# A change to a kernel

A Trainium2 kernel in raw Bass for eight cores. Each change is traced through the code before it is run; then its result is given, and at the end why.

## The inputs

From the reference program:

~~~python
kernel_name = 'mk_seq_postln_d1_jaxref_1024_9ee564'
~~~

The reference program's inputs, by name, type and shape, before any split over the cores:

~~~text
L0_attn_x: float32 [8, 2048, 1024]
L0_attn_W_DQ: float32 [1024, 256]
L0_attn_W_UQ: float32 [256, 1024]
L0_attn_W_QR: float32 [256, 512]
L0_attn_W_DKV: float32 [1024, 256]
L0_attn_W_UK: float32 [256, 1024]
L0_attn_W_UV: float32 [256, 1024]
L0_attn_W_KR: float32 [1024, 32]
L0_attn_W_O: float32 [1024, 1024]
L0_ffn_W_fc: float32 [4096, 1024]
L0_ffn_b_fc: float32 [4096]
L0_ffn_A_fc: float32 [16, 1024]
L0_ffn_B_fc: float32 [4096, 16]
L0_ffn_W_proj: float32 [1024, 4096]
L0_ffn_b_proj: float32 [1024]
L0_ffn_A_proj: float32 [16, 4096]
L0_ffn_B_proj: float32 [1024, 16]
~~~

## The kernel

This version passes the check below. Parts that the changes do not touch are left out, as marked.

~~~python
import itertools
import math
import numpy as np
import concourse.bass as bass
import concourse.mybir as mybir
from concourse.bass_utils import run_bass_kernel_spmd
F32 = mybir.dt.float32
F16 = mybir.dt.float16
BF16 = mybir.dt.bfloat16
I8 = mybir.dt.int8
AF = mybir.ActivationFunctionType
ALU = mybir.AluOpType
AXX = mybir.AxisListType.X
S = 2048
D = 1024
H = 16
DH = 64
DHR = 32
DL = 256
DQK = DH + DHR
FF = 4096
RL = 16
MAGIC = 12582912.0
ISQ = 1.0 / math.sqrt(float(DQK))
TC = 256
NTC = S // TC
HI = math.exp(80.0 * ISQ)
LO = math.exp(-80.0 * ISQ)
NPAIR = 8
def pair_units():
    units = []
    for qb in range(4):
        for kt in range(4 * qb + 1):
            units.append((qb, [kt]))
        units += [(qb, [4 * qb + 3, 4 * qb + 1]), (qb, [4 * qb + 2])]
    return units
TILES = pair_units()
NU = len(TILES)
NG = NU * NPAIR
QB_END = [sum(1 for qb, _ in TILES if qb <= b) for b in range(4)]
LAG = 5
NPT = 8
NK = 64
def parts(u):
    qb, kts = TILES[u]
    out, o = [], 0
    for kt in kts:
        qlo = max(512 * qb, 128 * kt)
        out.append((kt, qlo, 512 * qb + 512 - qlo, o))
        o += out[-1][2]
    return out
def width(u):
    return sum(n for _, _, n, _ in parts(u))
def diagonal(u):
    qb, kts = TILES[u]
    return 128 * sum(kt >= 4 * qb for kt in kts)
CLIPS = list(itertools.accumulate(
    (diagonal(g % NU) > 0) + (width(g % NU) > diagonal(g % NU)) for g in range(NG)))
SCALE_AT = NG - 26
def block_end(n):
    return NU * (n // 4) + QB_END[n % 4] - 1
LN_AT = {block_end(n) + LAG: n for n in range(4 * NPAIR)}
EXP_AT = {g + 1: n for g, n in LN_AT.items()}
NORM_AT = {g + 2: n for g, n in LN_AT.items()}
NEXT_AT = (5, 12, 18, 29)
def score_items():
    items = []
    for c in range(NPAIR):
        for u in range(NU):
            items.append(("unit", NU * c + u, 0))
            if u in NEXT_AT and c + 1 < NPAIR:
                items.append(("next", c + 1, NEXT_AT.index(u)))
            if NU * c + u == SCALE_AT + 8:
                items.append(("scale", 0, 0))
    return items
ITEMS = score_items()
def build():
    nc = bass.Bass("TRN2", target_bir_lowering=False)
    def din(name, shape):
        return nc.dram_tensor(name, list(shape), F32, kind="ExternalInput")
# ... lines 81 to 100 left out
    out = nc.dram_tensor("out", [D, S], F32, kind="ExternalOutput")
    base = (nc.sbuf_base + 63) // 64 * 64
    def at(name, shape, dtype, off):
        size = shape[1] * mybir.dt.size(dtype)
        assert off % 32 == 0 and base + off + size <= nc.sbuf_top, name
        return nc.alloc_sbuf_tensor_at(name, list(shape), dtype, offset=base + off)
    XA = at("XA", [128, 8 * S], BF16, 0)
    def xa(i, tok, n):
        c = 4096 * (tok // 512) + 512 * i + tok % 512
        return XA[:, c:c + n]
    WQR = at("WQR", [128, 4 * H * DHR], BF16, 139776)
    WUV = at("WUV", [128, 2 * D], BF16, 143872)
    WDQ = at("WDQ", [128, 8 * DL], BF16, 147968)
    WDKV = at("WDKV", [128, 8 * DL], BF16, 152064)
    WKR = at("WKR", [128, 16 * DHR], BF16, 156160)
    RC = at("RC", [128, S], BF16, 157184)
    RDm = at("RDm", [128, S], BF16, 161280)
    RT = [at("RT%d" % i, [128, 512], BF16, 165376 + 1024 * i) for i in range(2)]
    CQ = at("CQ", [128, 2 * S], BF16, 32768)
    CKV = at("CKV", [128, 2 * S], BF16, 40960)
    QRt = at("QRt", [128, 4 * S], BF16, 49152)
    WUQ = at("WUQ", [128, 2 * D], BF16, 65536)
    WUK = at("WUK", [128, 2 * D], BF16, 69632)
    KRt = at("KRt", [32, S], BF16, 193024)
    QK = [at("QK%d" % b, [128, 4 * S], BF16, 73728 + 16384 * b) for b in range(2)]
    QH = [[QK[b][:, 2048 * i:2048 * i + 2048] for i in range(2)] for b in range(2)]
    KH = [[QK[b][:, 4096 + 2048 * i:6144 + 2048 * i] for i in range(2)] for b in range(2)]
    VP = at("VP", [128, 16 * D], BF16, 106496)
    PTB = [at("PT%d" % i, [128, 1024], BF16, 139264 + 2048 * i) for i in range(NPT)]
    RD = [at("RD%d" % i, [128, 512], F32, 155648 + 2048 * i) for i in range(2)]
    STG = at("STG", [128, 4096], F32, 176640)
    WOB = at("WOB", [128, 8 * D], BF16, 193024)
    TRI = at("TRI", [128, 512], BF16, 209408)
    ONES = at("ONES", [128, 64], BF16, 176128)
    QX = [at("QX%d" % i, [128, 1024], F32, 163840 + 4096 * i) for i in range(3)]
    XR = [at("XR%d" % i, [128, 4096], F32, 32768 + 16384 * i) for i in range(3)]
    AFT = at("AFT", [128, 1024], BF16, 81920)
    APT = at("APT", [128, 1024], BF16, 83968)
    BSF = at("BSF", [128, 1024], BF16, 86016)
    BSP = at("BSP", [128, 1024], BF16, 88064)
    RTF = at("RTF", [128, 32 * D], BF16, 90112)
    RTP = [at("RTP%d" % i, [128, 4096], BF16, o) for i, o in
           enumerate([163840, 49152, 57344, 65536, 73728, 32768, 40960, 155648])]
    YB = [at("YB%d" % i, [128, 512], BF16, 155648 + 1024 * i) for i in range(2)]
    YQ = [at("YQ%d" % i, [128, 512], BF16, 157696 + 1024 * i) for i in range(2)]
    MBC = at("MBC", [128, 512], F32, 159744)
    RSC = at("RSC", [128, 512], F32, 161792)
    UPt = at("UPt", [128, TC], BF16, 172032)
    PTMP = [at("PTMP%d" % i, [128, TC], F32, 172544 + 1024 * i) for i in range(2)]
    TSQ = [at("TSQ%d" % i, [128, TC], BF16, 174592 + 512 * i) for i in range(2)]
    UO = at("UO", [128, 512], BF16, 175616)
    UZ = [at("UZ%d" % r, [128, 512], BF16, 185856 + 1024 * r) for r in range(4)]
    HH = at("HH", [128, 32 * TC], BF16, 193024)
    OST = [at("OST%d" % i, [128, TC], F32, 176640 + 1024 * i) for i in range(4)]
    OSX = [at("OSX%d" % i, [128, TC], F32, 193024 + 1024 * i) for i in range(8)]
    MB2 = at("MB2", [128, TC], F32, 180736)
    RS2 = at("RS2", [128, TC], F32, 181760)
    MXW = at("MXW", [128, 64], F32, 210432)
    MXT = at("MXT", [1, 256], F32, 159744)
    MX1 = at("MX1", [1, 64], F32, 211328)
    MXR = at("MXR", [128, 2], F32, 211584)
    SML = at("SML", [128, 16], F32, 211616)
    ONERF = at("ONERF", [1, 128], F32, 211680)
    ONEM = at("ONEM", [128, 128], BF16, 212192)
    BFCS = at("BFCS", [128, 32], F32, 212448)
    BPRS = at("BPRS", [128, 8], F32, 212576)
    MAGC = at("MAGC", [128, 1], F32, 212608)
    BIG = nc.alloc_psum_tensor("BIG", [128, 1024], F32)
    PSD = [nc.alloc_psum_tensor("PSD%d" % i, [128, 1024], F32) for i in range(2)]
    PSB = [PSD[0][:, 0:512], PSD[0][:, 512:1024], PSD[1][:, 0:512], PSD[1][:, 512:1024]] + \
        [nc.alloc_psum_tensor("PS%d" % i, [128, 512], F32) for i in (4, 5)]
    BK = [PSB[0], PSB[1], PSB[2], PSB[3], PSB[4], PSB[5], BIG[:, 0:512], BIG[:, 512:1024]]
    OB = [PSB[4], BIG[:, 0:512]]
    DB = [PSB[5], BIG[:, 512:1024]]
    UPB = [BK[0], BK[2], BK[3], BK[1], BK[4]]
    DNB = [BK[4], BK[5], BK[1]]
    sem = nc.alloc_semaphore
# ... lines 178 to 201 left out
    s_ax = sem("s_ax")
    d_x2 = [sem("d_x2_%d" % i) for i in range(4)]
    s_mxr = sem("s_mxr")
    d_mx = sem("d_mx")
    s_mx1 = sem("s_mx1")
    s_smm = sem("s_smm")
    s_sml = sem("s_sml")
    d_wo = sem("d_wo")
    s_wom = sem("s_wom")
    s_y = sem("s_y")
    d_qw = [sem("d_qw%d" % i) for i in range(7)]
    s_q1 = sem("s_q1")
    s_q1v = sem("s_q1v")
    s_q2 = sem("s_q2")
    s_yc = sem("s_yc")
    s_sq1 = sem("s_sq1")
    s_st1 = sem("s_st1")
    s_l1 = sem("s_l1")
    s_l1n = sem("s_l1n")
    s_l1r = sem("s_l1r")
    s_sub = sem("s_sub")
    s_xt = sem("s_xt")
    d_bias = sem("d_bias")
    d_ad = sem("d_ad")
    s_um = sem("s_um")
# ... lines 227 to 244 left out
    for stage, nb in (("A", 0), ("A", 1), ("B", 0), ("A", 2), ("B", 1), ("A", 3), ("B", 2), ("B", 3)):
# ... lines 246 to 251 left out
    ON_ACT = ("kv", "q", "v")
    ON_DVE = ("kr", "qr", "qs")
    acts = list(itertools.accumulate(1 if g[0] in ON_ACT else 0 for g in groups))
    dves = list(itertools.accumulate(1 if g[0] in ON_DVE else 0 for g in groups))
    def evicted(e, j):
        kind, nb, _ = groups[j]
        if kind in ON_ACT:
            e.wait_ge(s_eva, acts[j])
        elif kind in ON_DVE:
            e.wait_ge(s_evd, dves[j])
        elif kind == "pq":
            e.wait_ge(s_qcp, nb + 1)
        else:
            e.wait_ge(s_kcp, nb + 1)
    def piece(k):
        if k < 32:
            return wFCr[128 * k:128 * k + 128, :], RTF[:, 1024 * k:1024 * k + 1024], 0
        r = (k - 32) % 4
        return (wPRr[128 * (k - 32):128 * (k - 32) + 128, :],
                RTP[(k - 32) // 4][:, 1024 * r:1024 * r + 1024], 3)
    BUF = [k % 7 if k < 28 else k % 4 for k in range(NK)]
    USE = [BUF[:k + 1].count(BUF[k]) for k in range(NK)]
    def slot_of(k):
        b = BUF[k]
        return STG[:, 1024 * b:1024 * b + 1024] if b < 4 else QX[b - 4][:, :]
    def landed(e, k):
        e.wait_ge(d_qw[BUF[k]], 16 * USE[k])
    def quant_upto(dc):
        return min(NK, 53 + 3 * dc)
    def normal_of(s):
        return (s - 10) // 8, (s - 10) % 8
    def qk_of(b, i, nb):
        return QK[b][64 * i:64 * i + 64, :].rearrange("p (k h t) -> p k h t", k=2, h=2)[
            :, :, i, 512 * nb:512 * nb + 512]
    def released(e, j):
        kind, a, nb = ITEMS[j]
        if kind == "unit":
            e.wait_ge(s_exp, a + 1)
        elif kind == "next":
            e.wait_ge(s_qcp, 4 * a + nb + 1)
            e.wait_ge(s_kcp, 4 * a + nb + 1)
        else:
            e.wait_ge(s_sml, 1)
    def heads2(t, a, b):
        return t[:, 0:1024].rearrange("p (h x) -> p h x", h=2)[:, :, a:b]
    def y2(t, dc):
        return xa(dc, TC * t, TC)
    def sp(e):
        e.dma_start(BFCS[:, :], bFC[:, :]).then_inc(d_bias, 16)
# ... lines 301 to 305 left out
        def rotary(c):
            e.wait_ge(s_qro, 13 + c // 2)
            for i, lo in ((0, 64), (1, 32)):
                h = 2 * c + i
                e.dma_start(QK[c % 2][lo:lo + 32, 2048 * i:2048 * i + 2048],
                            QRt[32 * (h % 4):32 * (h % 4) + 32,
                                2048 * (h // 4):2048 * (h // 4) + 2048]).then_inc(d_qr[c % 2], 16)
# ... lines 313 to 317 left out
        e.wait_ge(s_mxr, 2)
        e.dma_start(MXT[0:1, 0:256], MXR[:, 0:2]).then_inc(d_mx, 16)
        e.wait_ge(s_ax, 64)
        for k in range(NK):
            if USE[k] > 1:
                e.wait_ge(s_q2, k - BUF[:k][::-1].index(BUF[k]))
            e.dma_start(slot_of(k), piece(k)[0]).then_inc(d_qw[BUF[k]], 16)
        for n in range(8 * NTC):
            t, dc = n // 8, n % 8
            e.wait_ge(s_o2, n + 1)
            src = OSX[dc] if t == NTC - 1 else OST[n % 4]
            e.dma_start(out[128 * dc:128 * dc + 128, TC * t:TC * t + TC],
                        src[:, 0:TC]).then_inc(d_out[n % 4], 16)
        for i in range(4):
            e.wait_ge(d_out[i], 16 * 2 * NTC)
    def pool(e):
        def load(dst, src, done):
            e.dma_start(dst, src).then_inc(done, 16)
# ... lines 336 to 350 left out
        for ci in range(64):
            mat = wFCr if ci < 32 else wPRr
            j = ci % 32
            if ci >= 4:
                e.wait_ge(s_ax, ci - 3)
            e.dma_start(STG[:, 1024 * (ci % 4):1024 * (ci % 4) + 1024],
                        mat[128 * j:128 * j + 128, :]).then_inc(d_ax[ci % 4], 16)
            if ci >= 40 and ci % 2 == 0 and ci < 56:
                ds = (ci - 40) // 2
                if ds == 0:
                    e.wait_ge(d_kr[0], 32)
                    e.wait_ge(d_kr[1], 32)
                e.dma_start(WOB[:, 1024 * ds:1024 * ds + 1024],
                            wOr[128 * ds:128 * ds + 128, :]).then_inc(d_wo, 16)
        e.wait_ge(s_kcp, 4 * NPAIR)
        e.wait_ge(s_qcp, 4 * NPAIR)
        e.wait_ge(d_qr[1], 32 * 4)
        for i in range(12):
            nb, o = i // 4, 1024 * (i % 4)
            e.wait_ge(s_qk, NU * (NPAIR - 1) + NU * i // 13)
            e.dma_start(XR[nb][:, o:o + 1024],
                        xP[:, 4096 * nb + o:4096 * nb + o + 1024]).then_inc(d_x2[nb], 16)
        for dst, src in ((AFT, aFCp), (APT, aPRp), (BSF, bFCp), (BSP, bPRp)):
            e.wait_ge(s_qk, NG - 6)
            e.dma_start(dst[:, :], src[:, :]).then_inc(d_ad, 16)
        e.wait_ge(s_xt, 8)
        for o in range(0, 4096, 1024):
            e.dma_start(XR[0][:, o:o + 1024], xP[:, 12288 + o:13312 + o]).then_inc(d_x2[3], 16)
    def pe(e):
        for k, (kind, nb, m) in enumerate(groups):
# ... lines 381 to 398 left out
            else:
# ... lines 400 to 419 left out
                for l, (lhs, rhs) in enumerate(pairs):
                    mm = e.matmul(bank[:, 0:512], lhs, rhs, start=(l == 0), stop=(l == 1))
            mm.then_inc(s_mm0, 1)
        def scores(g, slot):
            c, u = g // NU, g % NU
            for i, rows in ((0, 96), (1, 128)):
                for kt, qlo, ext, at in parts(u):
                    for hf in range(2):
                        mm = e.matmul(
                            PSD[slot][64 * hf:64 * hf + 64, 512 * i + at:512 * i + at + ext],
                            KH[c % 2][i][0:rows, 128 * kt + 64 * hf:128 * kt + 64 * hf + 64],
                            QH[c % 2][i][0:rows, qlo:qlo + ext], start=True, stop=True)
            mm.then_inc(s_qk, 1)
        def produce(c, nb, slot):
            for k, (w, x) in enumerate(((WUQ, CQ), (WUK, CKV))):
                for l in range(2):
                    for i in range(2):
                        o = D * l + 128 * c + 64 * i
                        mm = e.matmul(PSD[slot][64 * i:64 * i + 64, 512 * k:512 * k + 512],
                                      w[:, o:o + 64],
                                      x[:, 2048 * l + 512 * nb:2048 * l + 512 * nb + 512],
                                      start=(l == 0), stop=(l == 1))
            mm.then_inc(s_prd, 1)
        def attend(g):
            c, u = g // NU, g % NU
# ... lines 445 to 457 left out
            for kt, qlo, ext, at in parts(u):
                lq = qlo - 512 * qb
                for i in range(2):
                    mm = e.matmul(DB[n % 2][64 * i:64 * i + 64, lq:lq + ext], ONES[:, :],
                                  PTB[g % NPT][:, 512 * i + at:512 * i + at + ext],
                                  start=first, stop=last)
            mm.then_inc(s_pv, 1)
        e.wait_ge(s_zero, 4)
        e.wait_ge(s_ones, 1)
        e.wait_ge(s_eva, acts[-1])
        e.wait_ge(s_evd, dves[-1])
        for j, (kind, a, nb) in enumerate(ITEMS):
# ... lines 470 to 477 left out
            if kind == "unit":
                scores(a, j % 2)
                if a >= LAG and (j + 1 == len(ITEMS) or ITEMS[j + 1][0] != "next"):
                    attend(a - LAG)
            elif kind == "next":
                produce(a, nb, j % 2)
                attend(ITEMS[j - 1][1] - LAG)
            else:
                e.wait_ge(s_mx1, 16)
                e.matmul(PSD[j % 2][:, 0:6], ONERF[0:1, :], MX1[0:1, 32:38], start=True,
# ... lines 488 to 490 left out
        def sums(s):
            nb, ds = s // 8, s % 8
            bank = 4 + 2 * (nb % 2)
            if ds == 0:
                if nb < 2:
                    e.wait_ge(s_nrm, 4 * NPAIR - 1 + nb)
                elif nb >= 2:
                    e.wait_ge(s_l1, 3 * (nb - 1))
            e.wait_ge(s_yc, s + 1)
            e.matmul(BK[bank][:, 0:512], ONEM[:, :], YB[s % 2][:, :],
                     start=(ds == 0), stop=(ds == 7))
            e.wait_ge(s_sq1, s + 1)
            e.matmul(BK[bank + 1][:, 0:512], ONEM[:, :], YQ[s % 2][:, :],
                     start=(ds == 0), stop=(ds == 7)).then_inc(s_st1, 1)
        def adapt(nb):
            if nb == 0:
                e.wait_ge(d_ad, 16 * 4)
                e.wait_ge(s_l1, 9)
            e.wait_ge(s_xt, 8 * nb + 8)
            for i in range(8):
                mm = e.matmul(BK[4 if nb == 0 else 3][:, 0:512], AFT[:, 128 * i:128 * i + 128],
                              xa(i, 512 * nb, 512), start=(i == 0), stop=(i == 7))
            mm.then_inc(s_um, 1)
        e.wait_ge(d_wo, 16 * 8)
        for s in range(32):
            nb, ds = s // 8, s % 8
            if ds == 0:
                e.wait_ge(s_nrm, 4 * NPAIR - 3 + nb)
            if s >= 4:
                e.wait_ge(s_y, s - 3)
            else:
                e.wait_ge(s_exp, NG)
            for hc in range(8):
                mm = e.matmul(BK[s % 4][:, 0:512],
                              WOB[:, 1024 * ds + 128 * hc:1024 * ds + 128 * hc + 128],
                              xa(hc, 512 * nb, 512), start=(hc == 0), stop=(hc == 7))
            mm.then_inc(s_wom, 1)
            if s >= 2:
                sums(s - 2)
# ... lines 530 to 533 left out
        def statistics(t, dc):
            n = 8 * t + dc
            if dc == 0:
                if t:
                    e.wait_ge(s_l2, 3 * t)
                else:
                    e.wait_ge(s_l1, 12)
            e.wait_ge(s_y2, n + 1)
            e.matmul(BK[6][:, 0:TC], ONEM[:, :], y2(t, dc),
                     start=(dc == 0), stop=(dc == 7))
            e.wait_ge(s_sq2, n + 1)
            e.matmul(BK[7][:, 0:TC], ONEM[:, :], TSQ[n % 2][:, 0:TC],
                     start=(dc == 0), stop=(dc == 7)).then_inc(s_stm, 1)
        def up(t, oc):
            k = 32 * t + oc
            if t == 0:
                e.wait_ge(s_q2, oc + 1)
            if oc == 0:
                e.wait_ge(s_uo, 5 + 4 * (t // 2) if t else 1)
                e.wait_ge(s_xt, 8 * (t // 2) + 8)
                if t:
                    e.wait_ge(s_upt, t)
                else:
                    e.wait_ge(s_y, 32)
            if t and oc in (3, 4):
                e.wait_ge(s_pa, 8 * t - 5 + oc)
            if oc >= 5:
                e.wait_ge(s_gelu, k - 4)
            for i in range(8):
                e.matmul(UPB[oc % 5][:, 0:TC], RTF[:, 1024 * oc + 128 * i:1024 * oc + 128 * i + 128],
                         xa(i, TC * t, TC), start=(i == 0), stop=False)
            q, r, o = oc // 4, oc % 4, TC * (t % 2)
            if t:
                lhs, rhs = BSF[:, 128 * q:128 * q + 128], UZ[r][:, o:o + TC]
            else:
                rows = slice(32 * r, 32 * r + 16)
                lhs, rhs = BSF[rows, 128 * q:128 * q + 128], UO[rows, o:o + TC]
            e.matmul(UPB[oc % 5][:, 0:TC], lhs, rhs, start=False, stop=True).then_inc(s_fc, 1)
        def down(t, dc):
            n = 8 * t + dc
            if t == 0:
                e.wait_ge(s_q2, 32 + 4 * dc + 4)
            if dc >= 3:
                e.wait_ge(s_pa, n - 2)
            elif dc < 2 and t:
                e.wait_ge(s_pa, n - 1)
            for f in range(32):
# ... lines 581 to 584 left out
        def adapter(t, dc):
            e.wait_ge(s_upt, t + 1)
            e.matmul(DNB[dc % 3][:, 0:TC], BSP[:, 128 * dc:128 * dc + 128], UPt[:, 0:TC],
                     start=False, stop=True).then_inc(s_pr, 1)
        for t in range(NTC):
            for oc in range(32):
                up(t, oc)
                if t and oc == 1:
                    statistics(t - 1, 7)
            e.wait_ge(s_gelu, 32 * t + 30)
            down(t, 0)
            e.wait_ge(s_gelu, 32 * t + 32)
            for f in range(32):
                j = f % 4
                mm = e.matmul(BK[0][32 * j:32 * j + 32, 0:TC], APT[:, 32 * f:32 * f + 32],
                              HH[:, TC * f:TC * f + TC], start=(f < 4), stop=(f >= 28))
            mm.then_inc(s_upm, 1)
            down(t, 1)
            adapter(t, 0)
# ... lines 604 to 613 left out
    def act(e):
        def logarithm(n):
            e.wait_ge(s_pv, block_end(n) + 1)
            if n >= 2:
                e.wait_ge(s_nrm, n - 1)
            e.activation(RD[n % 2][:, :], DB[n % 2][:, 0:512], AF.Ln).then_inc(s_dln, 1)
        def reciprocal(n):
            e.wait_ge(s_dln, n + 1)
            e.activation(RD[n % 2][:, :], RD[n % 2][:, :], AF.Exp, scale=-1.0).then_inc(s_rd, 1)
        def deviation(nb):
            e.wait_ge(s_l1, 3 * nb + 3)
            e.activation(RSC[:, :], RSC[:, :], AF.Ln).then_inc(s_l1n, 1)
            e.wait_ge(s_l1n, nb + 1)
            e.activation(RSC[:, :], RSC[:, :], AF.Exp, scale=-0.5).then_inc(s_l1r, 1)
        for k, (kind, nb, m) in enumerate(groups):
            bank = BK[k % 8]
            if kind in ON_ACT or kind == "pq":
                e.wait_ge(s_mm0, k + 1)
            if kind in ("kv", "q"):
                dst = CKV if kind == "kv" else CQ
                e.copy(dst[:, 2048 * m + 512 * nb:2048 * m + 512 * nb + 512],
                       bank[:, 0:512]).then_inc(s_eva, 1)
            elif kind == "v":
                o = D * (4 * nb + m // 2) + 512 * (m % 2)
                e.copy(VP[:, o:o + 512], bank[:, 0:512]).then_inc(s_eva, 1)
            elif kind == "pq":
                e.copy(QH[0][0][0:64, 512 * nb:512 * nb + 512], bank[0:64, 0:512])
                e.copy(QH[0][1][64:128, 512 * nb:512 * nb + 512],
                       bank[64:128, 0:512]).then_inc(s_qcp, 1)
        for j, (kind, a, nb) in enumerate(ITEMS):
            if kind == "unit":
                ext = width(a % NU)
                e.wait_ge(s_qk, a + 1)
                if a >= NPT:
                    e.wait_ge(s_pv, a - NPT + 1)
                e.activation(heads2(PTB[a % NPT], 0, ext), heads2(PSD[j % 2], 0, ext), AF.Exp,
                             scale=ISQ).then_inc(s_exp, 1)
                if a in LN_AT:
                    logarithm(LN_AT[a])
                if a in EXP_AT:
                    reciprocal(EXP_AT[a])
            elif kind == "next":
                e.wait_ge(s_prd, 4 * a + nb - 3)
                e.copy(qk_of(a % 2, 0, nb), PSD[j % 2][0:64, 0:1024].rearrange(
                    "p (k t) -> p k t", k=2)).then_inc(s_qcp, 1)
        logarithm(4 * NPAIR - 1)
        reciprocal(4 * NPAIR - 1)
        e.wait_ge(s_sml, 1)
        for s in range(32):
            nb, ds = s // 8, s % 8
            if s >= 7:
                sl = slot_of(s)
                landed(e, s)
                e.activation(sl, sl, AF.Identity, bias=MAGC[:, 0:1],
                             scale=SML[:, 0:1]).then_inc(s_q1, 1)
            y = XR[nb % 3][:, 512 * ds:512 * ds + 512]
            e.wait_ge(s_y, s + 1)
            if s == 0:
                e.wait_ge(s_nrm, 4 * NPAIR)
            if s >= 2:
                e.wait_ge(s_st1, s - 1)
            e.copy(YB[s % 2][:, :], y).then_inc(s_yc, 1)
            e.activation(YQ[s % 2][:, :], y, AF.Square).then_inc(s_sq1, 1)
            if s in (9, 17, 25):
                deviation(nb - 1)
        deviation(3)
        def deviations(t):
            e.wait_ge(s_l2, 3 * t + 3)
            e.activation(RS2[:, :], RS2[:, :], AF.Ln).then_inc(s_ln, 1)
            e.wait_ge(s_ln, t + 1)
            e.activation(RS2[:, :], RS2[:, :], AF.Exp, scale=-0.5).then_inc(s_rs, 1)
        e.wait_ge(d_bias, 32)
        for t in range(NTC):
            for oc in range(32):
                k = 32 * t + oc
                e.wait_ge(s_fc, k + 1)
                if t:
                    e.wait_ge(s_pr, 8 * t)
                e.activation(HH[:, TC * oc:TC * oc + TC], UPB[oc % 5][:, 0:TC], AF.Gelu,
                             bias=BFCS[:, oc:oc + 1], scale=SML[:, 2:3]).then_inc(s_gelu, 1)
            if t:
                deviations(t - 1)
            for dc in range(8):
# ... lines 697 to 700 left out
                e.activation(PTMP[n % 2][:, 0:TC], DNB[dc % 3][:, 0:TC],
                             AF.Identity, bias=BPRS[:, dc:dc + 1],
                             scale=SML[:, 5:6]).then_inc(s_pa, 1)
                e.wait_ge(s_y2, n + 1)
                if n >= 2:
# ... lines 706 to 709 left out
    def dve(e):
        def round_piece(k):
            landed(e, k)
            e.tensor_scalar(slot_of(k), slot_of(k), SML[:, 0:1] if k < 32 else SML[:, 3:4], MAGIC,
                            ALU.mult, ALU.add).then_inc(s_q1v, 1)
        def integers(k):
            if 7 <= k < 32:
                e.wait_ge(s_q1, k - 6)
            else:
                e.wait_ge(s_q1v, k + 1 if k < 7 else k - 24)
            e.tensor_scalar(piece(k)[1], slot_of(k), MAGIC, None,
                            ALU.subtract).then_inc(s_q2, 1)
        def quant_step(k):
            if 32 <= k < NK:
                round_piece(k)
            if k:
                integers(k - 1)
        e.memset(ONES[:, :], 1.0).then_inc(s_ones, 1)
        for b in range(2):
            e.memset(QK[b][0:32, 2048:4096], 0.0).then_inc(s_zero, 1)
            e.memset(QK[b][0:32, 6144:8192], 0.0).then_inc(s_zero, 1)
        e.memset(MAGC[:, :], MAGIC)
        e.memset(ONEM[:, :], 1.0 / 1024.0)
        e.memset(ONERF[0:1, :], 1.0)
# ... lines 734 to 741 left out
        for k, (kind, nb, m) in enumerate(groups):
            bank = BK[k % 8]
            tok = slice(512 * nb, 512 * nb + 512)
            if kind in ON_DVE or kind == "pk":
                e.wait_ge(s_mm0, k + 1)
            if kind == "kr":
# ... lines 748 to 751 left out
                keys += 1
                e.tensor_mul(RT[0][0:32, :], bank[0:32, 0:512], RC[0:32, tok])
                e.tensor_mul(RT[1][0:32, :], bank[32:64, 0:512], RDm[32:64, tok]).then_inc(s_evd, 1)
                e.wait_ge(s_evd, dves[k])
                e.tensor_add(KRt[0:32, tok], RT[0][0:32, :], RT[1][0:32, :]).then_inc(s_kro, 1)
            elif kind == "qr":
                e.wait_ge(s_kro, keys)
                if queries:
                    e.wait_ge(s_qro, queries)
                queries += 1
                e.tensor_mul(RT[0][:, :], bank[:, 0:512], RC[:, tok]).then_inc(s_evd, 1)
            elif kind == "qs":
                e.tensor_mul(RT[1][:, :], bank[:, 0:512], RDm[:, tok]).then_inc(s_evd, 1)
                e.wait_ge(s_evd, dves[k])
                e.tensor_add(QRt[:, 2048 * m:2048 * m + 2048][:, tok], RT[0][:, :],
                             RT[1][:, :]).then_inc(s_qro, 1)
            elif kind == "pk":
                e.tensor_copy(KH[0][0][0:64, tok], bank[0:64, 0:512])
                e.tensor_copy(KH[0][1][64:128, tok], bank[64:128, 0:512]).then_inc(s_kcp, 1)
        def absmax(ci):
            e.wait_ge(d_ax[ci % 4], 16 * (ci // 4 + 1))
            e.tensor_reduce(MXW[:, ci:ci + 1], STG[:, 1024 * (ci % 4):1024 * (ci % 4) + 1024],
                            AXX, ALU.max, apply_absolute_value=True).then_inc(s_ax, 1)
        def normalise(n):
            c, qb = n // 4, n % 4
            e.wait_ge(s_rd, n + 1)
            e.tensor_mul(xa(c, 512 * qb, 512), OB[n % 2][:, 0:512], RD[n % 2][:, :]).then_inc(s_nrm, 1)
        def scale(m):
            c = 8 * m
            n = 8 * m
# ... lines 782 to 790 left out
            e.tensor_scalar(MX1[0:1, c + 2:c + 3], MX1[0:1, c + 2:c + 3], -1.0, 2.0, ALU.mult,
                            ALU.add).then_inc(s_mx1, 1)
            e.wait_ge(s_mx1, n + 4)
            e.tensor_mul(MX1[0:1, c + 1:c + 2], MX1[0:1, c + 1:c + 2],
                         MX1[0:1, c + 2:c + 3]).then_inc(s_mx1, 1)
            e.wait_ge(s_mx1, n + 5)
            for j, (src, f) in enumerate(((c + 1, 127.0), (c + 1, 254.0), (c, 1.0 / 127.0))):
                e.tensor_scalar(MX1[0:1, 32 + 3 * m + j:33 + 3 * m + j], MX1[0:1, src:src + 1], f,
                                None, ALU.mult).then_inc(s_mx1, 1)
        def moments(nb):
            bank = 4 + 2 * (nb % 2)
            e.wait_ge(s_st1, 8 * nb + 8)
            e.tensor_copy(MBC[:, :], BK[bank][:, 0:512]).then_inc(s_l1, 1)
            e.wait_ge(s_l1, 3 * nb + 1)
            e.wait_ge(s_xt, 8 * nb)
            e.tensor_mul(RSC[:, :], MBC[:, :], MBC[:, :]).then_inc(s_l1, 1)
            e.wait_ge(s_l1, 3 * nb + 2)
            e.scalar_tensor_tensor(RSC[:, :], BK[bank + 1][:, 0:512], 1e-5, RSC[:, :], ALU.add,
                                   ALU.subtract).then_inc(s_l1, 1)
        def factor(nb):
            e.wait_ge(s_um, nb + 1)
            if nb == 0:
                e.tensor_scalar(UO[:, :], BK[4][:, 0:512], SML[:, 1:2], None,
                                ALU.mult).then_inc(s_uo, 1)
            else:
                for r in range(4):
                    rows = slice(32 * r, 32 * r + 32)
                    e.tensor_scalar(UZ[r][rows, :], BK[3][rows, 0:512], SML[rows, 1:2], None,
                                    ALU.mult).then_inc(s_uo, 1)
        e.wait_ge(d_w["tri"], 16)
        for j, (kind, g, _) in enumerate(ITEMS):
            if j + 1 < len(ITEMS):
                then, c, nb = ITEMS[j + 1]
                if then == "next":
                    e.wait_ge(s_prd, 4 * c + nb - 3)
                    e.tensor_copy(qk_of(c % 2, 1, nb), PSD[(j + 1) % 2][64:128, 0:1024].rearrange(
                        "p (k t) -> p k t", k=2)).then_inc(s_kcp, 1)
                elif then == "scale":
                    e.wait_ge(s_smm, 1)
                    e.tensor_copy(SML[:, 0:6], PSD[(j + 1) % 2][:, 0:6]).then_inc(s_sml, 1)
            if kind != "unit":
                continue
# ... lines 833 to 838 left out
            if lo:
                e.scalar_tensor_tensor(heads2(pt, 0, lo), heads2(pt, 0, lo), LO,
                                       TRI[:, 0:2 * lo].rearrange("p (h x) -> p h x", h=2),
                                       ALU.max, ALU.min).then_inc(s_clip, 1)
            if ext > lo:
                e.tensor_scalar(heads2(pt, lo, ext), heads2(pt, lo, ext), HI, LO, ALU.min,
                                ALU.max).then_inc(s_clip, 1)
            if g % 4 == 1 and g < 256:
# ... lines 847 to 852 left out
            if g in (SCALE_AT, SCALE_AT + 4):
                scale((g - SCALE_AT) // 4)
            if SCALE_AT + 12 <= g and g % 2 == 0:
                if g == SCALE_AT + 12:
                    e.wait_ge(s_sml, 1)
                round_piece((g - SCALE_AT - 12) // 2)
        normalise(4 * NPAIR - 1)
        for s in range(42):
            nb, ds = s // 8, s % 8
            if s < 32:
                y = XR[nb % 3][:, 512 * ds:512 * ds + 512]
                if ds == 0:
                    e.wait_ge(d_x2[nb], 16 * 4)
                e.wait_ge(s_wom, s + 1)
                e.tensor_add(y, BK[s % 4][:, 0:512], y).then_inc(s_y, 1)
            mb, md = normal_of(s)
            if 0 <= mb < 4:
                y = XR[mb % 3][:, 512 * md:512 * md + 512]
                if md == 0:
                    e.wait_ge(s_l1r, mb + 1)
                e.tensor_sub(y, y, MBC[:, :]).then_inc(s_sub, 1)
            if s == 0:
                e.wait_ge(s_pv, NG)
            quant_step(s)
            if 0 <= mb < 4:
                e.wait_ge(s_sub, 8 * mb + md + 1)
                e.tensor_mul(xa(md, 512 * mb, 512), y, RSC[:, :]).then_inc(s_xt, 1)
            if s in (9, 17, 25, 33):
                moments(nb - 1)
            if s == 31:
                factor(0)
        def centre(t, dc):
            n = 8 * t + dc
            if t < NTC - 1:
                if n >= 4:
                    e.wait_ge(d_out[n % 4], 16 * (n // 4))
                o = OST[n % 4]
            else:
                o = OSX[dc]
            e.tensor_sub(o[:, 0:TC], y2(t, dc), MB2[:, :]).then_inc(s_o1, 1)
        def divide(t, dc):
            n = 8 * t + dc
            if dc == 0:
                e.wait_ge(s_rs, t + 1)
            e.wait_ge(s_o1, n + 1)
            o = OST[n % 4] if t < NTC - 1 else OSX[dc]
            e.tensor_mul(o[:, 0:TC], o[:, 0:TC], RS2[:, :]).then_inc(s_o2, 1)
        kq = 42
        for t in range(NTC):
            if t == 0:
                while kq <= quant_upto(-1):
                    quant_step(kq)
                    kq += 1
            e.wait_ge(s_upm, t + 1)
            if t:
                e.wait_ge(s_pr, 8 * t)
            e.tensor_scalar(UPt[:, 0:TC], BK[0][:, 0:TC], SML[:, 4:5], None,
                            ALU.mult).then_inc(s_upt, 1)
            for dc in range(8):
                n = 8 * t + dc
                if t == 0:
                    while kq <= quant_upto(dc):
                        quant_step(kq)
                        kq += 1
                e.wait_ge(s_pa, n + 1)
                if t and dc == 0:
# ... lines 919 to 926 left out
                if dc == 5 and t == 0:
# ... lines 928 to 930 left out
                    for r in range(4):
                        rows = slice(32 * r, 32 * r + 32)
                        e.tensor_copy(UZ[r][rows, :], UO[rows, :]).then_inc(s_uo, 1)
            if t:
                divide(t - 1, 7)
                e.wait_ge(s_o2, 8 * t)
            e.wait_ge(s_stm, 8 * t + 8)
            e.tensor_copy(MB2[:, :], BK[6][:, 0:TC]).then_inc(s_l2, 1)
            e.wait_ge(s_l2, 3 * t + 1)
            e.tensor_mul(RS2[:, :], MB2[:, :], MB2[:, :]).then_inc(s_l2, 1)
            e.wait_ge(s_l2, 3 * t + 2)
            e.scalar_tensor_tensor(RS2[:, :], BK[7][:, 0:TC], 1e-5, RS2[:, :], ALU.add,
                                   ALU.subtract).then_inc(s_l2, 1)
        for dc in range(8):
            centre(NTC - 1, dc)
        for dc in range(8):
            divide(NTC - 1, dc)
    with nc.Block("main") as blk:
# ... lines 949 to 952 left out
        blk.gpsimd(pool)
    return nc
_HOST_CACHE = {}
def _host_constants():
# ... lines 957 to 969 left out
    tri = np.tile(tri, (1, 4))
# ... lines 971 to 979 left out
    def beside(a):
        a = f32(a)
        return f32(a.reshape(-1, 128, a.shape[1]).transpose(1, 0, 2).reshape(128, -1))
# ... lines 983 to 1025 left out
~~~

## The check

Each version is built for the chip and then run in the instruction-level simulator with its race detector on. The run must end, and the outputs must be finite and agree with the reference within bounds. A version can fail by a data race, a semaphore race, a deadlock, NaN or inf, wrong values, a read of memory that it has not written, or a refusal by the build. The simulator fills memory that was never written with NaN and refuses most reads of bytes that still belong to an earlier tile.

## Change 1, to the kernel above

~~~diff
--- before.py
+++ after.py
@@ -143,8 +143,7 @@
            enumerate([163840, 49152, 57344, 65536, 73728, 32768, 40960, 155648])]
     YB = [at("YB%d" % i, [128, 512], BF16, 155648 + 1024 * i) for i in range(2)]
     YQ = [at("YQ%d" % i, [128, 512], BF16, 157696 + 1024 * i) for i in range(2)]
-    MBC = at("MBC", [128, 512], F32, 159744)
-    RSC = at("RSC", [128, 512], F32, 161792)
+    RSC = [at("RSC%d" % i, [128, 512], F32, 159744 + 2048 * i) for i in range(2)]
     UPt = at("UPt", [128, TC], BF16, 172032)
     PTMP = [at("PTMP%d" % i, [128, TC], F32, 172544 + 1024 * i) for i in range(2)]
     TSQ = [at("TSQ%d" % i, [128, TC], BF16, 174592 + 512 * i) for i in range(2)]
@@ -209,7 +208,7 @@
     d_wo = sem("d_wo")
     s_wom = sem("s_wom")
     s_y = sem("s_y")
-    d_qw = [sem("d_qw%d" % i) for i in range(7)]
+    d_qw = [sem("d_qw%d" % i) for i in range(15)]
     s_q1 = sem("s_q1")
     s_q1v = sem("s_q1v")
     s_q2 = sem("s_q2")
@@ -217,6 +216,7 @@
     s_sq1 = sem("s_sq1")
     s_st1 = sem("s_st1")
     s_l1 = sem("s_l1")
+    s_l1c = sem("s_l1c")
     s_l1n = sem("s_l1n")
     s_l1r = sem("s_l1r")
     s_sub = sem("s_sub")
@@ -269,17 +269,24 @@
         r = (k - 32) % 4
         return (wPRr[128 * (k - 32):128 * (k - 32) + 128, :],
                 RTP[(k - 32) // 4][:, 1024 * r:1024 * r + 1024], 3)
-    BUF = [k % 7 if k < 28 else k % 4 for k in range(NK)]
+    BUF = [k % 7 for k in range(32)] + [7, 8, 9, 10, 0, 1, 2, 3, 11, 12, 13, 14] + \
+        [k % 4 for k in range(44, NK)]
     USE = [BUF[:k + 1].count(BUF[k]) for k in range(NK)]
+    ON_SCALAR = range(7, 38)
     def slot_of(k):
         b = BUF[k]
-        return STG[:, 1024 * b:1024 * b + 1024] if b < 4 else QX[b - 4][:, :]
+        if b < 4:
+            return STG[:, 1024 * b:1024 * b + 1024]
+        if b < 7:
+            return QX[b - 4][:, :]
+        return XR[1 + (b - 7) // 4][:, 1024 * ((b - 7) % 4):1024 * ((b - 7) % 4) + 1024]
     def landed(e, k):
         e.wait_ge(d_qw[BUF[k]], 16 * USE[k])
     def quant_upto(dc):
-        return min(NK, 53 + 3 * dc)
+        return min(NK, 56 + 3 * dc)
     def normal_of(s):
-        return (s - 10) // 8, (s - 10) % 8
+        md = {3: [0], 4: [1], 5: [2], 6: [3], 7: [4, 5], 0: [6, 7]}.get(s % 8, [])
+        return (s - 9) // 8, md if s >= 11 else []
     def qk_of(b, i, nb):
         return QK[b][64 * i:64 * i + 64, :].rearrange("p (k h t) -> p k h t", k=2, h=2)[
             :, :, i, 512 * nb:512 * nb + 512]
@@ -321,6 +328,8 @@
         for k in range(NK):
             if USE[k] > 1:
                 e.wait_ge(s_q2, k - BUF[:k][::-1].index(BUF[k]))
+            if BUF[k] in (7, 11):
+                e.wait_ge(s_xt, 16 if BUF[k] == 7 else 24)
             e.dma_start(slot_of(k), piece(k)[0]).then_inc(d_qw[BUF[k]], 16)
         for n in range(8 * NTC):
             t, dc = n // 8, n % 8
@@ -494,8 +503,8 @@
             if ds == 0:
                 if nb < 2:
                     e.wait_ge(s_nrm, 4 * NPAIR - 1 + nb)
-                elif nb >= 2:
-                    e.wait_ge(s_l1, 3 * (nb - 1))
+                else:
+                    e.wait_ge(s_sub, 8 * (nb - 1))
             e.wait_ge(s_yc, s + 1)
             e.matmul(BK[bank][:, 0:512], ONEM[:, :], YB[s % 2][:, :],
                      start=(ds == 0), stop=(ds == 7))
@@ -505,10 +514,10 @@
         def adapt(nb):
             if nb == 0:
                 e.wait_ge(d_ad, 16 * 4)
-                e.wait_ge(s_l1, 9)
+                e.wait_ge(s_l1, 6)
             e.wait_ge(s_xt, 8 * nb + 8)
             for i in range(8):
-                mm = e.matmul(BK[4 if nb == 0 else 3][:, 0:512], AFT[:, 128 * i:128 * i + 128],
+                mm = e.matmul(BK[5 if nb == 0 else 3][:, 0:512], AFT[:, 128 * i:128 * i + 128],
                               xa(i, 512 * nb, 512), start=(i == 0), stop=(i == 7))
             mm.then_inc(s_um, 1)
         e.wait_ge(d_wo, 16 * 8)
@@ -537,7 +546,7 @@
                 if t:
                     e.wait_ge(s_l2, 3 * t)
                 else:
-                    e.wait_ge(s_l1, 12)
+                    e.wait_ge(s_sub, 32)
             e.wait_ge(s_y2, n + 1)
             e.matmul(BK[6][:, 0:TC], ONEM[:, :], y2(t, dc),
                      start=(dc == 0), stop=(dc == 7))
@@ -557,6 +566,8 @@
                     e.wait_ge(s_y, 32)
             if t and oc in (3, 4):
                 e.wait_ge(s_pa, 8 * t - 5 + oc)
+            elif oc == 4:
+                e.wait_ge(s_sub, 24)
             if oc >= 5:
                 e.wait_ge(s_gelu, k - 4)
             for i in range(8):
@@ -621,10 +632,11 @@
             e.wait_ge(s_dln, n + 1)
             e.activation(RD[n % 2][:, :], RD[n % 2][:, :], AF.Exp, scale=-1.0).then_inc(s_rd, 1)
         def deviation(nb):
-            e.wait_ge(s_l1, 3 * nb + 3)
-            e.activation(RSC[:, :], RSC[:, :], AF.Ln).then_inc(s_l1n, 1)
+            rsc = RSC[nb % 2]
+            e.wait_ge(s_l1, 2 * nb + 2)
+            e.activation(rsc[:, :], rsc[:, :], AF.Ln).then_inc(s_l1n, 1)
             e.wait_ge(s_l1n, nb + 1)
-            e.activation(RSC[:, :], RSC[:, :], AF.Exp, scale=-0.5).then_inc(s_l1r, 1)
+            e.activation(rsc[:, :], rsc[:, :], AF.Exp, scale=-0.5).then_inc(s_l1r, 1)
         for k, (kind, nb, m) in enumerate(groups):
             bank = BK[k % 8]
             if kind in ON_ACT or kind == "pq":
@@ -658,14 +670,16 @@
                     "p (k t) -> p k t", k=2)).then_inc(s_qcp, 1)
         logarithm(4 * NPAIR - 1)
         reciprocal(4 * NPAIR - 1)
+        def round_piece(k):
+            sl = slot_of(k)
+            landed(e, k)
+            e.activation(sl, sl, AF.Identity, bias=MAGC[:, 0:1],
+                         scale=SML[:, 0:1] if k < 32 else SML[:, 3:4]).then_inc(s_q1, 1)
         e.wait_ge(s_sml, 1)
         for s in range(32):
             nb, ds = s // 8, s % 8
-            if s >= 7:
-                sl = slot_of(s)
-                landed(e, s)
-                e.activation(sl, sl, AF.Identity, bias=MAGC[:, 0:1],
-                             scale=SML[:, 0:1]).then_inc(s_q1, 1)
+            if s in (10, 18, 26):
+                deviation((s - 10) // 8)
             y = XR[nb % 3][:, 512 * ds:512 * ds + 512]
             e.wait_ge(s_y, s + 1)
             if s == 0:
@@ -674,9 +688,11 @@
                 e.wait_ge(s_st1, s - 1)
             e.copy(YB[s % 2][:, :], y).then_inc(s_yc, 1)
             e.activation(YQ[s % 2][:, :], y, AF.Square).then_inc(s_sq1, 1)
-            if s in (9, 17, 25):
-                deviation(nb - 1)
+            if s >= 3:
+                round_piece(s + 4)
         deviation(3)
+        round_piece(36)
+        round_piece(37)
         def deviations(t):
             e.wait_ge(s_l2, 3 * t + 3)
             e.activation(RS2[:, :], RS2[:, :], AF.Ln).then_inc(s_ln, 1)
@@ -713,17 +729,16 @@
             e.tensor_scalar(slot_of(k), slot_of(k), SML[:, 0:1] if k < 32 else SML[:, 3:4], MAGIC,
                             ALU.mult, ALU.add).then_inc(s_q1v, 1)
         def integers(k):
-            if 7 <= k < 32:
+            if k in ON_SCALAR:
                 e.wait_ge(s_q1, k - 6)
             else:
-                e.wait_ge(s_q1v, k + 1 if k < 7 else k - 24)
+                e.wait_ge(s_q1v, k + 1 if k < 7 else k - 30)
             e.tensor_scalar(piece(k)[1], slot_of(k), MAGIC, None,
                             ALU.subtract).then_inc(s_q2, 1)
         def quant_step(k):
-            if 32 <= k < NK:
+            if k < NK:
                 round_piece(k)
-            if k:
-                integers(k - 1)
+            integers(k - 1)
         e.memset(ONES[:, :], 1.0).then_inc(s_ones, 1)
         for b in range(2):
             e.memset(QK[b][0:32, 2048:4096], 0.0).then_inc(s_zero, 1)
@@ -798,19 +813,29 @@
                 e.tensor_scalar(MX1[0:1, 32 + 3 * m + j:33 + 3 * m + j], MX1[0:1, src:src + 1], f,
                                 None, ALU.mult).then_inc(s_mx1, 1)
         def moments(nb):
-            bank = 4 + 2 * (nb % 2)
+            bank, rsc = 4 + 2 * (nb % 2), RSC[nb % 2]
             e.wait_ge(s_st1, 8 * nb + 8)
-            e.tensor_copy(MBC[:, :], BK[bank][:, 0:512]).then_inc(s_l1, 1)
-            e.wait_ge(s_l1, 3 * nb + 1)
-            e.wait_ge(s_xt, 8 * nb)
-            e.tensor_mul(RSC[:, :], MBC[:, :], MBC[:, :]).then_inc(s_l1, 1)
-            e.wait_ge(s_l1, 3 * nb + 2)
-            e.scalar_tensor_tensor(RSC[:, :], BK[bank + 1][:, 0:512], 1e-5, RSC[:, :], ALU.add,
+            if nb >= 2:
+                e.wait_ge(s_xt, 8 * nb - 8)
+            e.tensor_copy(rsc[:, :], BK[bank][:, 0:512]).then_inc(s_l1c, 1)
+            e.wait_ge(s_l1c, nb + 1)
+            e.tensor_mul(rsc[:, :], rsc[:, :], rsc[:, :]).then_inc(s_l1, 1)
+            e.wait_ge(s_l1, 2 * nb + 1)
+            e.scalar_tensor_tensor(rsc[:, :], BK[bank + 1][:, 0:512], 1e-5, rsc[:, :], ALU.add,
                                    ALU.subtract).then_inc(s_l1, 1)
+        def centred(nb, md):
+            y = XR[nb % 3][:, 512 * md:512 * md + 512]
+            if md == 0:
+                e.wait_ge(s_l1r, nb + 1)
+            e.tensor_sub(y, y, BK[4 + 2 * (nb % 2)][:, 0:512]).then_inc(s_sub, 1)
+        def normal(nb, md):
+            y = XR[nb % 3][:, 512 * md:512 * md + 512]
+            e.wait_ge(s_sub, 8 * nb + md + 1)
+            e.tensor_mul(xa(md, 512 * nb, 512), y, RSC[nb % 2][:, :]).then_inc(s_xt, 1)
         def factor(nb):
             e.wait_ge(s_um, nb + 1)
             if nb == 0:
-                e.tensor_scalar(UO[:, :], BK[4][:, 0:512], SML[:, 1:2], None,
+                e.tensor_scalar(UO[:, :], BK[5][:, 0:512], SML[:, 1:2], None,
                                 ALU.mult).then_inc(s_uo, 1)
             else:
                 for r in range(4):
@@ -857,30 +882,43 @@
                     e.wait_ge(s_sml, 1)
                 round_piece((g - SCALE_AT - 12) // 2)
         normalise(4 * NPAIR - 1)
-        for s in range(42):
+        for s in range(32):
             nb, ds = s // 8, s % 8
-            if s < 32:
-                y = XR[nb % 3][:, 512 * ds:512 * ds + 512]
-                if ds == 0:
-                    e.wait_ge(d_x2[nb], 16 * 4)
-                e.wait_ge(s_wom, s + 1)
-                e.tensor_add(y, BK[s % 4][:, 0:512], y).then_inc(s_y, 1)
-            mb, md = normal_of(s)
-            if 0 <= mb < 4:
-                y = XR[mb % 3][:, 512 * md:512 * md + 512]
-                if md == 0:
-                    e.wait_ge(s_l1r, mb + 1)
-                e.tensor_sub(y, y, MBC[:, :]).then_inc(s_sub, 1)
+            y = XR[nb % 3][:, 512 * ds:512 * ds + 512]
+            if ds == 0:
+                e.wait_ge(d_x2[nb], 16 * 4)
+            e.wait_ge(s_wom, s + 1)
+            e.tensor_add(y, BK[s % 4][:, 0:512], y).then_inc(s_y, 1)
+            mb, mds = normal_of(s)
+            for md in mds:
+                centred(mb, md)
             if s == 0:
                 e.wait_ge(s_pv, NG)
-            quant_step(s)
-            if 0 <= mb < 4:
-                e.wait_ge(s_sub, 8 * mb + md + 1)
-                e.tensor_mul(xa(md, 512 * mb, 512), y, RSC[:, :]).then_inc(s_xt, 1)
-            if s in (9, 17, 25, 33):
-                moments(nb - 1)
+            if s < 3:
+                for k in ((0, 1, 2), (3, 4), (5, 6))[s]:
+                    integers(k)
+            elif s >= 4:
+                integers(s + 3)
+            for md in mds:
+                normal(mb, md)
+            if s in (9, 17, 25):
+                moments((s - 9) // 8)
             if s == 31:
                 factor(0)
+        for md in (6, 7):
+            centred(2, md)
+        integers(35)
+        for md in (6, 7):
+            normal(2, md)
+        moments(3)
+        integers(36)
+        for k in range(38, 45):
+            quant_step(k)
+        for md in range(0, 8, 2):
+            centred(3, md)
+            centred(3, md + 1)
+            normal(3, md)
+            normal(3, md + 1)
         def centre(t, dc):
             n = 8 * t + dc
             if t < NTC - 1:
@@ -897,7 +935,7 @@
             e.wait_ge(s_o1, n + 1)
             o = OST[n % 4] if t < NTC - 1 else OSX[dc]
             e.tensor_mul(o[:, 0:TC], o[:, 0:TC], RS2[:, :]).then_inc(s_o2, 1)
-        kq = 42
+        kq = 45
         for t in range(NTC):
             if t == 0:
                 while kq <= quant_upto(-1):
~~~

### Trace

1. The diff, hunk by hunk.
 - MBC and RSC become RSC[0] at 159744 and RSC[1] at 161792, over the same 4096 bytes.
 - d_qw grows to 15 semaphores; s_l1c is new.
 - BUF sends pieces 32..35 to slots 7..10 (XR[1]), 36..39 to STG, 40..43 to slots 11..14 (XR[2]), and 44.. to STG. ON_SCALAR = 7..37; quant_upto and normal_of change.
 - SP gains s_xt waits (16, 24) before pieces 32 and 40.
 - PE: sums waits s_sub; adapt(0) moves to BK[5] with s_l1 >= 6; statistics waits s_sub 32; up(0,4) waits s_sub 24.
 - ACT: deviation uses RSC[nb%2] and moves to s = 10, 18, 26. round_piece(s+4) runs from s=3, then 36 and 37.
 - DVE: integers/quant_step counts, moments without MBC, centred reading the mean from PSUM, a new schedule, kq = 45.

2. Space and names. RSC ends at 163840, where QX0 starts, as before. MXT (159744) lies under RSC[0], but scale runs in the attention loop, ahead of moments(0). Slots 7..10 give `XR[1 + (b - 7) // 4]`, so XR[1] quarters at 49152, 53248, 57344, 61440; slots 11..14 give XR[2] from 65536 to 81920. AFT starts at 81920. Each slice is 1024 F32, the size of a piece.

3. Is every normalisation piece issued once? normal_of at s=11 gives (0,[0]), s=12 [1], 13 [2], 14 [3], 15 [4,5], and s=16 gives (7//8=0,[6,7]). s=17 and 18 give none. s=19..24 is block 1; s=27..31 gives block 2 md 0..5, and 6,7 follow the loop. Block 3 follows afterwards. s=3..8 is shut out by `s >= 11`. s_sub therefore rises in order, and `8 * nb + md + 1` names the matching subtraction even in pairs.

4. Integer order: s=0 does 0,1,2; s=1 3,4; s=2 5,6; s=4 does 7; s=31 does 34. Then 35, 36; quant_step(38) does 37; quant_step(44) does 43; kq=45 does 44; quant_step(64) does 63. s_q2 is therefore k+1 after piece k. s_q1: ACT does 7 at s=3, 35 at s=31, then 36, 37; piece k waits k-6, with 37 waiting 31. s_q1v: the attention loop rounds at g = 274..286 even, seven pieces; piece 38 is the eighth, and `k - 30` gives 8. The counts match.

5. Does DMA into XR[1] overtake a reader? SP waits s_xt >= 16, reached at DVE s=24 with normal(1,7). ACT's reads of block 1 feed YB/YQ, then sums(15), moments(1) and l1r, which centred(1,0) waits for. Piece 40 waits s_xt 24, reached after the loop, so XR[2] is also finished. SP issues in order, so 33..35 and 41..43 are covered by the same waits.

6. Do integer outputs destroy unread staging? Pieces 32..35 write RTP[0] at 163840..172032, that is QX0 and QX1, last used by 25 and 26. Pieces 36..39 write 49152..57344, XR[1] quarters 0 and 1, whose sources 32 and 33 were read earlier on the same queue after ACT's rounding was waited for. Pieces 40..43 write 57344..65536, sources 34 and 35. Pieces 44..47 write XR[2] quarters 0 and 1, sources 40 and 41; 48..51 take quarters 2 and 3. Piece 52 writes XR[0], after normal(3,7), since block 3 precedes kq=45. Pieces 60 to 63 write over YB, YQ and RSC; moments(3) waited for all sums and normal(3,7) is earlier. The Trainium skill (VectorE) warns about read-after-write without a wait; here rounding to integers and centred to normal have their s_q1, s_q1v or s_sub wait, and DVE's s_sub and s_q1v waits that lie between also cover its reads ahead of these overwrites.

7. STG reuse: BUF 0 holds 28, 36, 44, 48. Piece 36 waits s_q2 29, piece 44 waits 37, piece 48 waits 45; 45 waits for integers(37), done in quant_step(38). No slot has two DMAs outstanding, and landed asks for the full 16 per use. USE for BUF 0 counts 0,7,14,21,28,36.

8. Mean bank lifetime. Is BK[4] or BK[6] overwritten while centred reads it? Block 0 is in BK4/BK5. sums(16) waits s_sub 8, reached at DVE s=16; sums(24) waits 16, reached at s=24. Block 2's mean lives until centred(2,7). adapt(0) goes to BK5, whose squares moments(2) read by s_l1 = 6 (two increments per block; the copy now counts on s_l1c). up(0,4) is the first printed FFN user of BK4: `elif oc == 4` is reached for t=0 and waits 24. down(0,1) uses BK5 after s_uo >= 1 was taken at up(0,0). BK6/BK7 pass to statistics after s_sub 32. The Trainium skill on PSUM requires engines to be kept apart by bank and quadrant; BK4 and BK5 are separate full-bank allocations, so adapt(0) beside centred(2,*) is no collision.

9. RSC lifetime. moments(2) overwrites RSC[0] after s_xt 8; moments(3) overwrites RSC[1] after 16. Copy to square is guarded by s_l1c nb+1, square to variance by s_l1 2nb+1, and deviation waits 2nb+2. normal reads after l1r, taken at md 0 of centred. Operands are legal: tensor_sub has one PSUM input, the final multiply two SBUF inputs from partition 0, and scalar_tensor_tensor one PSUM input.

10. Cycle check around s=9..18. moments(0) at DVE s=9 needs sums(7), issued by PE after the wom of s=9, which needs s_y 6. ACT s=10 waits for that moments before its own copy; DVE s=9 needs nothing of ACT s=10. DVE s=11 waits l1r 1, from ACT s=10. PE sums(16) at s=18 waits DVE s=16, whose wom was issued before. At s=26, sums(24) waits DVE s=24, likewise earlier. ACT round(13) at s=9 needs integers(6), DVE s=2; a middle piece k needs integers(k-7) at DVE s=k-10, against ACT s=k-4.

11. The late end. ACT round(32) at s=28 needs DVE s=24. factor(0) at DVE s=31 needs adapt(0). Its call site and the last two sums are in the omitted PE lines; its awaited state (moments(2), DVE s=25) is the same point as the old count 9. Even if both sums precede it, ACT s=31 sends s_yc before round(35). DVE then does centred(2,6..7), integers(35) at s_q1 29, normal, moments(3). ACT deviation(3) follows, then 36 and 37; neither waits on later DVE work. Piece 40's s_xt 24 is already met before quant_step(40). No cycle appears.

12. FFN start. s_q2 is 53 before s_upm is awaited, and down(0,1) needs 40. At dc the DVE has s_q2 = min(64, 56+3dc), against 36+4dc; at dc=7 both are 64. UZ over STG slots 2 and 3 is written at dc 5, after integers(63) at dc 3. MB2 and RS2 come later still.

13. Values. piece 32.. on ACT uses SML[:,3:4], the projection scale DVE used. The skill says ACT's affine is one fused rounding, so a rare tie may round otherwise, by one quantisation step, as pieces 7..31 already allow. round of 0..6 precedes integers, and s_pv NG is awaited at s=0 before RTF is first written.

14. Weighing: every count, bank and overlay closes. The riskiest new access is the direct PSUM mean read in centred(2,7) against up(0,4) in BK4, closed by `e.wait_ge(s_sub, 24)`. The staging in XR[1] is closed by s_xt 16. Remaining doubt sits in the omitted PE lines. The forecast is a pass.

Verdict before the run: it passes the check (chance of passing: 88 in 100).

### Result

The version passed the check. It also gave the right result on a Trainium2 chip.

## Why change 1 passed

A near version deadlocked:

~~~text
DeadlockException: Deadlock detected!
simulate(): machine quiescent with 5 timeline(s) still parked — deadlock:
  Core 0: DVE waits for SP, SP waits for DVE.
  Core 0: DVE is stuck at I-1825 (EventSemaphore, just before kernel.py:729): d_qw11 (Sem167) is 0 and must be >= 16. SP I-249 (DMACopy, kernel.py:333) would add 16, but comes 1 instruction after I-248, where SP is stuck.
  Core 0: SP is stuck at I-248 (EventSemaphore, just before kernel.py:333): s_xt (Sem182) is 22 and must be >= 24. DVE I-1849 (TensorTensor, kernel.py:834) would add 1, but comes 24 instructions after I-1825, where DVE is stuck; 7 more instructions would add to it.
[cut]
~~~

From that version to this one:

~~~diff
--- before.py
+++ after.py
@@ -820,5 +820,5 @@
             e.tensor_copy(rsc[:, :], BK[bank][:, 0:512]).then_inc(s_l1c, 1)
             e.wait_ge(s_l1c, nb + 1)
-            e.tensor_mul(rsc[:, :], BK[bank][:, 0:512], rsc[:, :]).then_inc(s_l1, 1)
+            e.tensor_mul(rsc[:, :], rsc[:, :], rsc[:, :]).then_inc(s_l1, 1)
             e.wait_ge(s_l1, 2 * nb + 1)
             e.scalar_tensor_tensor(rsc[:, :], BK[bank + 1][:, 0:512], 1e-5, rsc[:, :], ALU.add,
@@ -906,5 +906,9 @@
             if s == 31:
                 factor(0)
+        for md in (6, 7):
+            centred(2, md)
         integers(35)
+        for md in (6, 7):
+            normal(2, md)
         moments(3)
         integers(36)
~~~

The easiest place to break is the new staging of pieces 40 to 43 in XR[2]. `BUF` gives piece 40 slot 11, and SP takes `e.wait_ge(s_xt, 16 if BUF[k] == 7 else 24)` before its DMA. XR[2] holds block 2, so 24 means that three blocks of eight normal steps are done.

`normal_of` gives block 2 only md 0 to 5 inside the loop: s = 27 to 31, and s = 31 gives two. That makes 16 + 6 = 22. The tail `centred(2, md)` and `normal(2, md)` for md 6 and 7 bring it to 24 before `quant_step(40)` makes DVE wait for piece 40.

The near version lacks those two loops. Its message shows `s_xt` at 22 against 24 for SP at I-248, and DVE at I-1825 waiting for `d_qw11`, which SP's next DMA I-249 would raise. Only eight increments were left behind DVE, block 3's. They cannot arrive, since DVE is parked ahead of them. The rule comes from the code and the message: a semaphore wait must be met by work placed before the point where the incrementing engine blocks on something that the waiter does only behind that wait.

The other differing line, which reads `BK[bank]` in the square, plays no part in the message.

The trace in hindsight. The forecast was right. Step 11 decided it ("Piece 40's s_xt 24 is already met before quant_step(40)"), on the count of step 3, which places md 6 and 7 of block 2 after the loop. Step 7 has one false list: "USE for BUF 0 counts 0,7,14,21,28,36". Slot 0 is also used by 44, 48, 52, 56 and 60, eleven uses in all; the conclusion stands. Steps 11 and 14 rested in part on left-out PE lines (the calls of adapt and the last two sums); the simulator pass shows no deadlock or race there, and the chip run gave the right result. Step 13's doubt about rare rounding ties did not push the outputs past the bounds.

To carry over. When a change stages DMAs in a buffer freed by a count of another engine's steps, sum the increments that engine issues before it first waits for such a DMA, the tail outside the loop included.
